# FFN phase, GpSimd base step: a one-element lead instruction ahead of each chain's scaled-base writes, with its constant and the raised setup count

A Trainium2 kernel in raw Bass, reviewed for correctness before it was run.

## The reference

~~~python
import numpy as np
import jax
import jax.numpy as jnp
def _softmax(x, axis=-1):
    return jax.nn.softmax(x, axis=axis)
def _gelu(x):
    return jax.nn.gelu(x, approximate=True)
def _silu(x):
    return jax.nn.silu(x)
def _sigmoid(x):
    return jax.nn.sigmoid(x)
def _layernorm(x, axis=-1, eps=1e-05):
    m = jnp.mean(x, axis=axis, keepdims=True)
    v = jnp.var(x, axis=axis, keepdims=True)
    return (x - m) / jnp.sqrt(v + eps)
def _scatter_add(tgt, idx, src, axis=0):
    return tgt.at[idx].add(src)
def _segment_sum(src, seg, n):
    return jax.ops.segment_sum(src, seg, n)
kernel_name = 'mk_hybrid_d1_jaxref_r4_30c344'
def setup_inputs(seed: int=0):
    np.random.seed(seed)
    _w = jnp.asarray
    def _L0_attn_a_setup():
        import math
        import jax, jax.numpy as jnp
        import numpy as np
        D_MODEL = 256
        D_STATE = 64
        BATCH = 8
        SEQLEN = 512
        def _reference_tuple_inner(x, log_Lam_real, Lam_imag, B_real, B_imag, C_real, C_imag, D, log_dt, W_out, b_out):
            B, L, H = x.shape
            N = log_Lam_real.shape[0]
            dt = jnp.exp(log_dt)
            Lam_r = -jnp.exp(log_Lam_real)
            mag = jnp.exp(Lam_r * dt)
            Lbar_r = mag * jnp.cos(Lam_imag * dt)
            Lbar_i = mag * jnp.sin(Lam_imag * dt)
            Bu_r = jnp.einsum('blh,nh->bln', x, dt * B_real)
            Bu_i = jnp.einsum('blh,nh->bln', x, dt * B_imag)
            def step(carry, bu):
                sr, si = carry
                bur, bui = bu
                nr = Lbar_r * sr - Lbar_i * si + bur
                ni = Lbar_r * si + Lbar_i * sr + bui
                return ((nr, ni), (nr, ni))
            sr0 = jnp.zeros((B, N), dtype=x.dtype)
            si0 = jnp.zeros((B, N), dtype=x.dtype)
            (sr, si), (SR, SI) = jax.lax.scan(step, (sr0, si0), (jnp.swapaxes(Bu_r, 0, 1), jnp.swapaxes(Bu_i, 0, 1)))
            y = jnp.einsum('lbn,hn->blh', SR, C_real) - jnp.einsum('lbn,hn->blh', SI, C_imag) + D * x
            out = y @ W_out.T + b_out
            return (out, (sr, si))
        key = jax.random.key(seed)
        ks = jax.random.split(key, 8)
        x = jax.random.normal(ks[0], (BATCH, SEQLEN, D_MODEL), dtype=jnp.float32)
        log_Lam_real = jnp.log(0.5 * jnp.ones((D_STATE,), dtype=jnp.float32))
        Lam_imag = math.pi * jnp.arange(D_STATE, dtype=jnp.float32)
        B_real = 0.02 * jax.random.normal(ks[1], (D_STATE, D_MODEL), dtype=jnp.float32)
        B_imag = 0.02 * jax.random.normal(ks[2], (D_STATE, D_MODEL), dtype=jnp.float32)
        C_real = 0.02 * jax.random.normal(ks[3], (D_MODEL, D_STATE), dtype=jnp.float32)
        C_imag = 0.02 * jax.random.normal(ks[4], (D_MODEL, D_STATE), dtype=jnp.float32)
        Dp = jnp.ones((D_MODEL,), dtype=jnp.float32)
        log_dt = jnp.zeros((1,), dtype=jnp.float32)
        W_out = 0.02 * jax.random.normal(ks[5], (D_MODEL, D_MODEL), dtype=jnp.float32)
        b_out = jnp.zeros((D_MODEL,), dtype=jnp.float32)
        return {'x': x, 'log_Lam_real': log_Lam_real, 'Lam_imag': Lam_imag, 'B_real': B_real, 'B_imag': B_imag, 'C_real': C_real, 'C_imag': C_imag, 'D': Dp, 'log_dt': log_dt, 'W_out': W_out, 'b_out': b_out}
    _L0_attn_a_in = _L0_attn_a_setup()
    def _L0_attn_b_setup():
        import jax, jax.numpy as jnp
        import numpy as np
        key = jax.random.key(seed)
        ks = jax.random.split(key, 5)
        B, T, C = (2, 512, 256)
        x = jax.random.normal(ks[0], (B, T, C), dtype=jnp.float32)
        Wqkv = jax.random.normal(ks[1], (C, 3 * C), dtype=jnp.float32) * C ** (-0.5)
        bqkv = jax.random.normal(ks[2], (3 * C,), dtype=jnp.float32) * 0.02
        Wproj = jax.random.normal(ks[3], (C, C), dtype=jnp.float32) * C ** (-0.5)
        bproj = jax.random.normal(ks[4], (C,), dtype=jnp.float32) * 0.02
        return {'x': x, 'Wqkv': Wqkv, 'bqkv': bqkv, 'Wproj': Wproj, 'bproj': bproj}
    _L0_attn_b_in = _L0_attn_b_setup()
    def _L0_ffn_setup():
        import jax, jax.numpy as jnp
        import numpy as np
        B, S, DIM = (4, 1024, 256)
        BASE_COUPLING = 0.1
        NUM_CYCLES = 3
        def _gelu(x):
            return jax.nn.gelu(x, approximate=False)
        def _coupling_net(h, w1, b1, w2, b2, w3, b3, w4, b4):
            h = _gelu(h @ w1 + b1)
            h = _gelu(h @ w2 + b2)
            h = _gelu(h @ w3 + b3)
            return jax.nn.sigmoid(h @ w4 + b4)
        def _global_net(h, w1, b1, w2, b2, w3, b3):
            h = _gelu(h @ w1 + b1)
            h = _gelu(h @ w2 + b2)
            return jax.nn.sigmoid(h @ w3 + b3)
        def _twist(x):
            o_r, o_i, p_r, p_i = jnp.split(x, 4, axis=-1)
            return jnp.concatenate([p_r, -p_i, -o_r, o_i], axis=-1)
        key = jax.random.key(seed)
        ks = jax.random.split(key, 9)
        d = DIM
        def w(k, fan_in, fan_out):
            return jax.random.normal(k, (fan_in, fan_out), dtype=jnp.float32) / np.sqrt(fan_in).astype(np.float32)
        inp = {'x': jax.random.normal(ks[0], (B, S, d), dtype=jnp.float32)}
        cn_dims = [(d, d), (d, d // 2), (d // 2, d // 4), (d // 4, 1)]
        for i, (a, b) in enumerate(cn_dims):
            inp[f'cn_w{i + 1}'] = w(ks[1 + i], a, b)
            inp[f'cn_b{i + 1}'] = jnp.zeros((b,), dtype=jnp.float32)
        gc_dims = [(d, d // 2), (d // 2, d // 4), (d // 4, 1)]
        for i, (a, b) in enumerate(gc_dims):
            inp[f'gc_w{i + 1}'] = w(ks[5 + i], a, b)
            inp[f'gc_b{i + 1}'] = jnp.zeros((b,), dtype=jnp.float32)
        inp['adaptive_range'] = jnp.full((1,), 0.2, dtype=jnp.float32)
        return inp
    _L0_ffn_in = _L0_ffn_setup()
    _d = {'L0_attn_a_x': _L0_attn_a_in['x'], 'L0_attn_a_log_Lam_real': _L0_attn_a_in['log_Lam_real'], 'L0_attn_a_Lam_imag': _L0_attn_a_in['Lam_imag'], 'L0_attn_a_B_real': _L0_attn_a_in['B_real'], 'L0_attn_a_B_imag': _L0_attn_a_in['B_imag'], 'L0_attn_a_C_real': _L0_attn_a_in['C_real'], 'L0_attn_a_C_imag': _L0_attn_a_in['C_imag'], 'L0_attn_a_D': _L0_attn_a_in['D'], 'L0_attn_a_log_dt': _L0_attn_a_in['log_dt'], 'L0_attn_a_W_out': _L0_attn_a_in['W_out'], 'L0_attn_a_b_out': _L0_attn_a_in['b_out'], 'L0_attn_b_Wqkv': _L0_attn_b_in['Wqkv'], 'L0_attn_b_bqkv': _L0_attn_b_in['bqkv'], 'L0_attn_b_Wproj': _L0_attn_b_in['Wproj'], 'L0_attn_b_bproj': _L0_attn_b_in['bproj'], 'L0_ffn_cn_w1': _L0_ffn_in['cn_w1'], 'L0_ffn_cn_b1': _L0_ffn_in['cn_b1'], 'L0_ffn_cn_w2': _L0_ffn_in['cn_w2'], 'L0_ffn_cn_b2': _L0_ffn_in['cn_b2'], 'L0_ffn_cn_w3': _L0_ffn_in['cn_w3'], 'L0_ffn_cn_b3': _L0_ffn_in['cn_b3'], 'L0_ffn_cn_w4': _L0_ffn_in['cn_w4'], 'L0_ffn_cn_b4': _L0_ffn_in['cn_b4'], 'L0_ffn_gc_w1': _L0_ffn_in['gc_w1'], 'L0_ffn_gc_b1': _L0_ffn_in['gc_b1'], 'L0_ffn_gc_w2': _L0_ffn_in['gc_w2'], 'L0_ffn_gc_b2': _L0_ffn_in['gc_b2'], 'L0_ffn_gc_w3': _L0_ffn_in['gc_w3'], 'L0_ffn_gc_b3': _L0_ffn_in['gc_b3'], 'L0_ffn_adaptive_range': _L0_ffn_in['adaptive_range']}
    _x0 = _d['L0_attn_a_x']
    _d['L0_attn_a_x'] = jax.random.normal(jax.random.fold_in(jax.random.key(seed), 1), (16, 1024, 256), dtype=_x0.dtype)
    del _x0
    return _d
def reference(L0_attn_a_x, L0_attn_a_log_Lam_real, L0_attn_a_Lam_imag, L0_attn_a_B_real, L0_attn_a_B_imag, L0_attn_a_C_real, L0_attn_a_C_imag, L0_attn_a_D, L0_attn_a_log_dt, L0_attn_a_W_out, L0_attn_a_b_out, L0_attn_b_Wqkv, L0_attn_b_bqkv, L0_attn_b_Wproj, L0_attn_b_bproj, L0_ffn_cn_w1, L0_ffn_cn_b1, L0_ffn_cn_w2, L0_ffn_cn_b2, L0_ffn_cn_w3, L0_ffn_cn_b3, L0_ffn_cn_w4, L0_ffn_cn_b4, L0_ffn_gc_w1, L0_ffn_gc_b1, L0_ffn_gc_w2, L0_ffn_gc_b2, L0_ffn_gc_w3, L0_ffn_gc_b3, L0_ffn_adaptive_range):
    def _L0_attn_a_ref(x, log_Lam_real, Lam_imag, B_real, B_imag, C_real, C_imag, D, log_dt, W_out, b_out):
        import math
        import jax, jax.numpy as jnp
        import numpy as np
        D_MODEL = 256
        D_STATE = 64
        BATCH = 8
        SEQLEN = 512
        def _reference_tuple_inner(x, log_Lam_real, Lam_imag, B_real, B_imag, C_real, C_imag, D, log_dt, W_out, b_out):
            B, L, H = x.shape
            N = log_Lam_real.shape[0]
            dt = jnp.exp(log_dt)
            Lam_r = -jnp.exp(log_Lam_real)
            mag = jnp.exp(Lam_r * dt)
            Lbar_r = mag * jnp.cos(Lam_imag * dt)
            Lbar_i = mag * jnp.sin(Lam_imag * dt)
            Bu_r = jnp.einsum('blh,nh->bln', x, dt * B_real)
            Bu_i = jnp.einsum('blh,nh->bln', x, dt * B_imag)
            def step(carry, bu):
                sr, si = carry
                bur, bui = bu
                nr = Lbar_r * sr - Lbar_i * si + bur
                ni = Lbar_r * si + Lbar_i * sr + bui
                return ((nr, ni), (nr, ni))
            sr0 = jnp.zeros((B, N), dtype=x.dtype)
            si0 = jnp.zeros((B, N), dtype=x.dtype)
            (sr, si), (SR, SI) = jax.lax.scan(step, (sr0, si0), (jnp.swapaxes(Bu_r, 0, 1), jnp.swapaxes(Bu_i, 0, 1)))
            y = jnp.einsum('lbn,hn->blh', SR, C_real) - jnp.einsum('lbn,hn->blh', SI, C_imag) + D * x
            out = y @ W_out.T + b_out
            return (out, (sr, si))
        return _reference_tuple_inner(x, log_Lam_real, Lam_imag, B_real, B_imag, C_real, C_imag, D, log_dt, W_out, b_out)[0]
    def _L0_attn_b_ref(x, Wqkv, bqkv, Wproj, bproj):
        import jax, jax.numpy as jnp
        import numpy as np
        B, T, C = x.shape
        n_head = 16
        hd = C // n_head
        x_proj = x @ Wqkv + bqkv
        q = x_proj[:, :, :C].reshape(B, n_head, T, hd)
        k = x_proj[:, :, C:2 * C].reshape(B, n_head, T, hd)
        v = x_proj[:, :, 2 * C:].reshape(B, n_head, T, hd)
        att = jnp.einsum('bhtd,bhsd->bhts', q, k) * (1.0 / jnp.sqrt(jnp.float32(hd)))
        causal = jnp.tril(jnp.ones((T, T), dtype=bool))
        att = jnp.where(causal, att, jnp.float32(-jnp.inf))
        att = jax.nn.softmax(att, axis=-1)
        y = att @ v
        y = jnp.transpose(y, (0, 2, 1, 3)).reshape(B, T, C)
        return y @ Wproj + bproj
    def _L0_ffn_ref(x, cn_w1, cn_b1, cn_w2, cn_b2, cn_w3, cn_b3, cn_w4, cn_b4, gc_w1, gc_b1, gc_w2, gc_b2, gc_w3, gc_b3, adaptive_range):
        import jax, jax.numpy as jnp
        import numpy as np
        B, S, DIM = (4, 1024, 256)
        BASE_COUPLING = 0.1
        NUM_CYCLES = 3
        def _gelu(x):
            return jax.nn.gelu(x, approximate=False)
        def _coupling_net(h, w1, b1, w2, b2, w3, b3, w4, b4):
            h = _gelu(h @ w1 + b1)
            h = _gelu(h @ w2 + b2)
            h = _gelu(h @ w3 + b3)
            return jax.nn.sigmoid(h @ w4 + b4)
        def _global_net(h, w1, b1, w2, b2, w3, b3):
            h = _gelu(h @ w1 + b1)
            h = _gelu(h @ w2 + b2)
            return jax.nn.sigmoid(h @ w3 + b3)
        def _twist(x):
            o_r, o_i, p_r, p_i = jnp.split(x, 4, axis=-1)
            return jnp.concatenate([p_r, -p_i, -o_r, o_i], axis=-1)
        global_context = x.mean(axis=1, keepdims=True)
        gf = _global_net(global_context, gc_w1, gc_b1, gc_w2, gc_b2, gc_w3, gc_b3)
        out = x
        for _ in range(NUM_CYCLES):
            tf = _coupling_net(out, cn_w1, cn_b1, cn_w2, cn_b2, cn_w3, cn_b3, cn_w4, cn_b4)
            combined = 0.7 * gf + 0.3 * tf
            coupling = BASE_COUPLING + adaptive_range * (combined - 0.5) * 2.0
            out = out + coupling * _twist(out)
        return out
    x = L0_attn_a_x
    x = x + _L0_attn_a_ref(_layernorm(x, axis=-1), L0_attn_a_log_Lam_real, L0_attn_a_Lam_imag, L0_attn_a_B_real, L0_attn_a_B_imag, L0_attn_a_C_real, L0_attn_a_C_imag, L0_attn_a_D, L0_attn_a_log_dt, L0_attn_a_W_out, L0_attn_a_b_out)
    x = x + _L0_ffn_ref(_layernorm(x, axis=-1), L0_ffn_cn_w1, L0_ffn_cn_b1, L0_ffn_cn_w2, L0_ffn_cn_b2, L0_ffn_cn_w3, L0_ffn_cn_b3, L0_ffn_cn_w4, L0_ffn_cn_b4, L0_ffn_gc_w1, L0_ffn_gc_b1, L0_ffn_gc_w2, L0_ffn_gc_b2, L0_ffn_gc_w3, L0_ffn_gc_b3, L0_ffn_adaptive_range)
    x = x + _L0_attn_b_ref(_layernorm(x, axis=-1), L0_attn_b_Wqkv, L0_attn_b_bqkv, L0_attn_b_Wproj, L0_attn_b_bproj)
    x = x + _L0_ffn_ref(_layernorm(x, axis=-1), L0_ffn_cn_w1, L0_ffn_cn_b1, L0_ffn_cn_w2, L0_ffn_cn_b2, L0_ffn_cn_w3, L0_ffn_cn_b3, L0_ffn_cn_w4, L0_ffn_cn_b4, L0_ffn_gc_w1, L0_ffn_gc_b1, L0_ffn_gc_w2, L0_ffn_gc_b2, L0_ffn_gc_w3, L0_ffn_gc_b3, L0_ffn_adaptive_range)
    return x
_drawn_inputs = setup_inputs
def setup_inputs(seed=0):
    import zlib
    import numpy as np
    out = dict(_drawn_inputs(seed))
    spreads = {'L0_attn_a_log_Lam_real': (-0.6931471824645996, 0.6),
     'L0_attn_a_D': (1.0, 0.2),
     'L0_attn_a_b_out': (0.0, 0.1),
     'L0_ffn_cn_b1': (0.0, 0.8),
     'L0_ffn_cn_b2': (0.0, 2.0),
     'L0_ffn_cn_b3': (0.0, 2.0),
     'L0_ffn_gc_b1': (0.0, 0.8),
     'L0_ffn_gc_b2': (0.0, 0.8)}
    factors = {'L0_attn_a_Lam_imag': 64.0,
     'L0_attn_a_B_real': 2.897,
     'L0_attn_a_B_imag': 2.896,
     'L0_attn_a_C_real': 2.882,
     'L0_attn_a_C_imag': 2.856,
     'L0_attn_b_bqkv': 8.0,
     'L0_attn_b_bproj': 5.972,
     'L0_ffn_cn_w1': 4.553,
     'L0_ffn_cn_w2': 4.775,
     'L0_ffn_cn_w3': 3.657,
     'L0_ffn_cn_w4': 4.124,
     'L0_ffn_gc_w1': 8.0,
     'L0_ffn_gc_w2': 8.0,
     'L0_ffn_gc_w3': 2.778}
    for name, (base, spread) in spreads.items():
        noise = np.random.default_rng([zlib.crc32(name.encode()), seed]).standard_normal(out[name].shape)
        drawn = base * np.exp(spread * noise) if base else spread * noise
        out[name] = jnp.asarray(drawn.astype(out[name].dtype))
    for name, factor in factors.items():
        out[name] = (out[name] * factor).astype(out[name].dtype)
    return out
~~~

## The kernel before

This version passed the check below.

Parts that the change does not touch are left out, as marked.

~~~python
from contextlib import ExitStack
import numpy as np
import concourse.bass as bass
from concourse import mybir
F32 = mybir.dt.float32
BF16 = mybir.dt.bfloat16
F32R = mybir.dt.float32r
I32 = mybir.dt.int32
ALU = mybir.AluOpType
ACT = mybir.ActivationFunctionType
AX = mybir.AxisListType
P = 128
D = 256
KT = D // P
L = 1024
CH = 512
TT = CH // P
NCH = L // CH
EPS = 1e-5
ROUND = 1.5 * 2.0 ** 23
TWO_PI = float(np.nextafter(np.float32(2 * np.pi), np.float32(0)))
class Chain:
# ... lines 23 to 40 left out
def ssm_phase(nc, sem, identf, x, x1, log_lam, lam_imag, b_real, b_imag, c_real, c_imag, d_skip, log_dt,
              w_out, b_out):
    N = log_lam.shape[0]
# ... lines 44 to 48 left out
    with ExitStack() as ctx:
        def sb(name, shape, dt=F32):
            return ctx.enter_context(nc.sbuf_tensor("ssm_" + name, shape, dt))
# ... lines 52 to 61 left out
        with ExitStack() as pre:
            def sbp(name, shape, dt=F32):
                return pre.enter_context(nc.sbuf_tensor("ssm_pre_" + name, shape, dt))
# ... lines 65 to 77 left out
            t_ps = pre.enter_context(nc.psum_tensor("ssm_pre_t", [P, 4, 512], F32))
            m_ps = pre.enter_context(nc.psum_tensor("ssm_pre_m", [P, 2, 512], F32))
# ... lines 80 to 220 left out
        var_eps = [sb(f"var_eps{k}", [P, TT]) for k in range(2)]
        carrier = sb("carrier", [1, 1])
        minus_half, eps = sb("minus_half", [P, TT]), sb("eps", [P, TT])
        u_cos, u_sin, u = sb("u_cos", [P, CH]), sb("u_sin", [P, CH]), sb("u", [P, CH])
# ... lines 225 to 227 left out
        turned_ps = ctx.enter_context(nc.psum_tensor("ssm_turned", [P, KT, CH], F32))
        bu_ps = [ctx.enter_context(nc.psum_tensor(f"ssm_bu{k}", [P, 2, CH], F32)) for k in range(2)]
        out_ps = ctx.enter_context(nc.psum_tensor("ssm_out", [P, TT, D], F32))
        x_loaded = [sem(f"ssm_x_loaded{k}") for k in range(2)]
        y_stored = [sem(f"ssm_y_stored{k}") for k in range(2)]
        (stats_done, moments_done, eps_added, rstd_ready, xn_ready, turned, xnT_ready, xnT_lo_ready, bu_ready, u_parts, u_ready,
         w_ready, w_turned, out_ready, xb_ready, y_ready, const_ready) = [sem("ssm_" + n) for n in (
             "stats_done", "moments_done", "eps_added", "rstd_ready", "xn_ready", "turned", "xnT_ready", "xnT_lo_ready", "bu_ready",
             "u_parts", "u_ready", "w_ready", "w_turned", "out_ready", "xb_ready", "y_ready", "const_ready")]
        n_steps = n_chunks // 2
        with nc.Block() as block:
# ... lines 239 to 262 left out
            def _(pool):
                nc.gpsimd.memset(eps[:, :], EPS).then_inc(const_ready, 1)
                nc.gpsimd.memset(minus_half[:, :], -0.5).then_inc(const_ready, 1)
                pool.wait_ge(const_ready, 2)
                def chunk(n, it, k, old):
                    pool.wait_ge(moments_done, n + 1)
# ... lines 269 to 287 left out
            def _(dve):
                def normalise(n, it, k, old):
# ... lines 290 to 295 left out
                    dve.wait_ge(stats_done, n + 1)
                    nc.vector.memset(carrier[:, :], 0.0)
                    for t in range(TT):
                        last = nc.vector.bn_aggr(moments[k][:, t, :], stats[k][:, t, :])
# ... lines 300 to 348 left out
                        scale(n + 2, k, True)
                    residual(n, it, k, old)
                slot(0, 0, 0, False, True)
                slot(1, 0, 1, False, True)
                with dve.Fori(1, n_steps - 1) as it:
                    for k in range(2):
                        slot(2 * it + k, it, k, True, True)
                it = n_steps - 1
                slot(2 * it, it, 0, True, False)
                residual(2 * it + 1, it, 1, True)
            @block.scalar
            def _(act):
                def evacuate(n, k, old):
                    act.wait_ge(turned, KT * n + 1)
                    if old:
                        act.wait_ge(out_ready, n - 1)
                    for f in range(KT):
                        if f:
                            act.wait_ge(turned, KT * n + f + 1)
                        nc.scalar.activation(xnT[k][:, f, :], turned_ps[:, f, :], ACT.Copy).then_inc(xnT_ready, 1)
                evacuate(0, 0, False)
                evacuate(1, 1, False)
                with act.Fori(1, n_steps) as it:
                    for k in range(2):
                        evacuate(2 * it + k, k, True)
            @block.tensor
            def _(pe):
                def turn(n, k, first):
                    pe.wait_ge(xn_ready, n + 1)
                    if not first:
                        pe.wait_ge(xnT_lo_ready, KT * n)
                    for f in range(KT):
                        for t in range(TT):
                            last = pe.transpose(turned_ps[:, f, t * P:(t + 1) * P], xn[k][:, t, f * P:(f + 1) * P],
                                                identf[:, :])
                        last.then_inc(turned, 1)
                def project(n, k, old):
                    for f in range(KT):
                        pe.wait_ge(xnT_ready, KT * n + f + 1)
                        if old and f == 0:
                            pe.wait_ge(u_parts, n - 1)
                        for m, parts in enumerate((bu_parts, bu_turned_parts)):
                            for i in range(2):
                                pe.matmul(bu_ps[k][:, m, :], parts[i][:, f, :], xnT[k][:, f, :],
                                          start=(f == 0 and i == 0), stop=False)
                    for f in range(KT):
                        pe.wait_ge(xnT_lo_ready, KT * n + f + 1)
                        for m, parts in enumerate((bu_parts, bu_turned_parts)):
                            last = pe.matmul(bu_ps[k][:, m, :], parts[0][:, f, :], xnT_lo[k][:, f, :],
                                             start=False, stop=(f == KT - 1))
                    last.then_inc(bu_ready, 1)
                def out(n, k, first):
                    if not first:
                        pe.wait_ge(y_ready, n)
                    pe.wait_ge(w_turned, n + 1)
                    for t in range(TT):
                        cols = slice(t * P, (t + 1) * P)
                        terms = [(xnT[k][:, f, cols], skip_parts[i][:, f, :]) for f in range(KT) for i in range(2)]
                        terms += [(xnT_lo[k][:, f, cols], skip_parts[0][:, f, :]) for f in range(KT)]
                        terms += [(w_cos[k][:, cols], out_cos_w[:, :]), (w_sin[k][:, cols], out_sin_w[:, :])]
                        for i, (lhs, rhs) in enumerate(terms):
                            last = pe.matmul(out_ps[:, t, :], lhs, rhs, start=(i == 0), stop=(i == len(terms) - 1))
                    last.then_inc(out_ready, 1)
                turn(0, 0, True)
                project(0, 0, False)
                def slot(n, k, first, old):
                    turn(n + 1, 1 - k, False)
                    project(n + 1, 1 - k, old or k == 1)
                    out(n, k, first)
                slot(0, 0, True, False)
                slot(1, 1, False, False)
                with pe.Fori(1, n_steps - 1) as it:
                    for k in range(2):
                        slot(2 * it + k, k, False, True)
                slot(2 * (n_steps - 1), 0, False, True)
                out(2 * (n_steps - 1) + 1, 1, False)
def ffn_semaphores(sem):
    names = ("stats_done moments_done eps_added rstd_ready std_ready z0_ready "
             "zT_turned zT_hi_ready zT_lo_ready uv_full uv_free "
             "turned h1_ready h2_done h2_ready h3_done h3_ready token_done token_ready "
             "global_done global_ready kappa_pos kappa_ready coupling_ready rotated "
             "prod_ready a_two_ready prods_ready b_pos_ready a_std_ready base_ready y_ready").split()
    return ([sem(f"ffn_x_loaded{c}") for c in range(2 * NCH)], [sem(f"ffn_y_stored{c}") for c in range(2 * NCH)],
            [sem("ffn_" + n) for n in names])
def ffn_phase(nc, sem, shared, start, name, identf, x1, x2, cn, gc, adaptive_range):
    HALF, QUARTER = D // 2, D // 4
    CHAINS = 2 * NCH
    SLOTS = 3 * CHAINS
    PAIRS = SLOTS // 2
    n_steps = x1.shape[0] // 2
    end = start + n_steps
    xs = x1.rearrange("b (c t p) d -> (b c) p t d", c=NCH, p=P)
    ys = x2.rearrange("b (c t p) d -> (b c) p t d", c=NCH, p=P)
    cn_w1, cn_b1, cn_w2, cn_b2, cn_w3, cn_b3, cn_w4, cn_b4 = cn
    gc_w1, gc_b1, gc_w2, gc_b2, gc_w3, gc_b3 = gc
    with ExitStack() as ctx:
        def sb(n, shape, dt=F32):
            return ctx.enter_context(nc.sbuf_tensor(name + n, shape, dt))
        def psum(n, shape):
            return ctx.enter_context(nc.psum_tensor(name + n, shape, F32))
        def sems(names):
            return [sem(name + n) for n in names.split()]
        w1, w2, w3 = sb("w1", [P, KT, D]), sb("w2", [P, KT, P]), sb("w3", [P, 64])
        w4 = sb("w4", [P, 2])
        g1w, g2w, g3w = sb("g1w", [P, KT, P]), sb("g2w", [P, 64]), sb("g3w", [64, P])
        g3col = sb("g3col", [64, 1])
        b1, b2, b3 = sb("b1", [P, KT]), sb("b2", [P, 1]), sb("b3", [P, 1])
        gb1, gb2 = sb("gb1", [P, 1]), sb("gb2", [64, 1])
        half_bias = sb("half_bias", [P, 2])
        b4_half, gb3_half = half_bias[:, 0:1], half_bias[:, 1:2]
        ar = sb("ar", [P, 1])
        ar_cols = sb("ar_cols", [P, 3])
        eps, minus_half = sb("eps", [P, TT]), sb("minus_half", [P, TT])
        ones2, minus_ones2 = sb("ones2", [P, TT, 2]), sb("minus_ones2", [P, TT, 2])
        carrier = sb("carrier", [1, 1])
        xt = [sb(f"x{c}", [P, TT, D]) for c in range(CHAINS)]
        z0 = [[sb(f"z{s}_{c}", [P, TT, D]) for c in range(CHAINS)] for s in range(2)]
        y = [sb(f"y{c}", [P, TT, D]) for c in range(CHAINS)]
        uv0_of_0 = [sb(f"uv0_0_{s}", [P, TT, 2 * D]) for s in range(2)]
        uv0_of = [None] + [sb(f"uv0_{c}", [P, TT, 2 * D]) for c in range(1, CHAINS)]
        uv1 = [sb(f"uv1_{c}", [P, TT, 2 * D]) for c in range(CHAINS)]
        wuv_hi, wuv_lo = sb("wuv_hi", [P, KT, 2 * D], F32R), sb("wuv_lo", [P, KT, 2 * D], F32R)
        zT_hi, zT_lo = sb("zT_hi", [P, KT, CH], F32R), sb("zT_lo", [P, KT, CH], F32R)
        h1 = [sb(f"h1_{k}", [P, KT, CH]) for k in range(2)]
        h2 = [sb(f"h2_{k}", [P, CH]) for k in range(2)]
        h3 = sb("h3", [P, CH])
        stats = [sb(f"stats{k}", [P, TT, 6]) for k in range(2)]
        moments = [[sb(f"moments{s}_{c}", [P, TT, 2]) for c in range(CHAINS)] for s in range(2)]
        std = [[sb(f"std{s}_{c}", [P, TT]) for c in range(CHAINS)] for s in range(2)]
        var_eps = sb("var_eps", [P, TT])
        rstd = [sb(f"rstd{c}", [P, TT]) for c in range(CHAINS)]
        tanh_token = sb("tanh_token", [P, TT, 2])
        c_pos = [[sb(f"c_pos{i}_{j}", [P, TT, 2]) for j in range(2)] for i in range(3)]
        c_neg = [sb(f"c_neg{j}", [P, TT, 2]) for j in range(2)]
        a_two, b_two = [[sb(f"{n}{j}", [P, TT, 2]) for j in range(2)] for n in ("a_two", "b_two")]
        b_pos, b_neg = [[sb(f"{n}{j}", [P, TT, 2]) for j in range(2)] for n in ("b_pos", "b_neg")]
        a_std = [sb(f"a_std{j}", [P, TT, 2]) for j in range(2)]
        prod, prod_a, prod_b, a_three = [sb(n, [P, TT, 2]) for n in ("prod", "prod_a", "prod_b", "a_three")]
        sums = sb("sums", [P, CHAINS, KT])
        g1, g2 = sb("g1", [P, 1]), sb("g2", [64, 1])
        tanh_global = sb("tanh_global", [P, 2])
        kappa = sb("kappa", [P, 2, 2])
        zT_ps = psum("zTp", [P, CH])
        uv_ps = [psum(f"uvp{k}", [P, 2 * D]) for k in range(2)]
        turned_ps = psum("turned", [P, KT, CH])
        h2_ps, h3_ps, token_ps = psum("h2p", [P, 512]), psum("h3p", [P, 512]), psum("tp", [P, 512])
        global_ps = token_ps[:, 256:260]
        x_loaded, y_stored, counted = shared
        (stats_done, moments_done, eps_added, rstd_ready, std_ready, z0_ready,
         zT_turned, zT_hi_ready, zT_lo_ready, uv_full, uv_free,
         turned, h1_ready, h2_done, h2_ready, h3_done, h3_ready, token_done, token_ready,
         global_done, global_ready, kappa_pos, kappa_ready, coupling_ready, rotated,
         prod_ready, a_two_ready, prods_ready, b_pos_ready, a_std_ready, base_ready, y_ready) = counted
        loaded, const_ready, weights_rounded, weights_ready = sems("loaded const_ready weights_rounded weights_ready")
        def column(v, n=P):
            return v.rearrange("(n a) -> n a", a=1) if n == v.shape[0] else \
                v.rearrange("(n a) -> n a", a=1).to_broadcast([n, 1])
        def uv0(s, c):
            return uv0_of_0[s] if c == 0 else uv0_of[c]
        def prepared_in(m):
            return m // 2 - 1 if 2 <= m <= 9 else None
        def steps(run):
            run(start, 0, True, False, False)
            run(start + 1, 1, False, False, False)
            def both(i):
                run(2 * i, 0, False, False, False)
                run(2 * i + 1, 1, False, False, False)
            return both, (lambda: run(end - 2, 0, False, True, False)), (lambda: run(end - 1, 1, False, True, True))
        loads = [
            (w1[:, :, :], cn_w1.rearrange("(k p) n -> p k n", p=P)),
            (w2[:, :, :], cn_w2.rearrange("(k p) n -> p k n", p=P)),
            (w3[:, :], cn_w3), (w4[0:64, 0:1], cn_w4), (w4[64:P, 1:2], cn_w4),
            (g1w[:, :, :], gc_w1.rearrange("(k p) n -> p k n", p=P)),
            (g2w[:, :], gc_w2), (g3col[:, :], gc_w3),
            (b1[:, :], cn_b1.rearrange("(k p) -> p k", p=P)),
            (b2[:, :], column(cn_b2)), (b3[0:64, :], column(cn_b3, 64)), (b3[64:P, :], column(cn_b3, 64)),
            (gb1[:, :], column(gc_b1)), (gb2[:, :], column(gc_b2, 64)),
            (b4_half, column(cn_b4)), (gb3_half, column(gc_b3)), (ar[:, :], column(adaptive_range)),
        ]
        with nc.Block() as block:
            @block.sync
            def _(sp):
                def load(it, c):
                    sp.wait_ge(z0_ready, CHAINS * (it - 1) + c + 1)
                    sp.dma_start(xt[c][:, :, :], xs[CHAINS * (it - start) + c]).then_inc(x_loaded[c], 16)
                def store(it, c):
                    sp.wait_ge(y_ready, CHAINS * it + c + 1)
                    sp.dma_start(ys[CHAINS * (it - start) + c], y[c][:, :, :]).then_inc(y_stored[c], 16)
                with nc.allow_non_contiguous_dma(reason="a few short columns, once"):
                    for c in range(CHAINS):
                        sp.dma_start(xt[c][:, :, :], xs[c]).then_inc(x_loaded[c], 16)
                        if c == 0:
                            sp.wait_ge(const_ready, 5)
                            for dst, src in loads:
                                sp.dma_start(dst, src).then_inc(loaded, 16)
                for c in range(CHAINS):
                    load(start + 1, c)
                def step(it, s, first, second_last, last):
                    more = not second_last
                    if more:
                        load(it + 2, 0)
                    if not first:
                        store(it - 1, 2)
                        store(it - 1, 3)
                    if more:
                        for c in range(1, CHAINS):
                            load(it + 2, c)
                    store(it, 0)
                    store(it, 1)
                both, before_last, at_last = steps(step)
                with sp.Fori(start // 2 + 1, end // 2 - 1) as i:
                    both(i)
                before_last()
                at_last()
                store(end - 1, 2)
                store(end - 1, 3)
                for c in range(CHAINS):
                    sp.wait_ge(y_stored[c], 16 * end)
            @block.gpsimd
            def _(pool):
                g = nc.gpsimd
                g.memset(eps[:, :], EPS).then_inc(const_ready, 1)
                g.memset(minus_half[:, :], -0.5).then_inc(const_ready, 1)
                g.memset(ones2[:, :, :], 1.0).then_inc(const_ready, 1)
                g.memset(minus_ones2[:, :, :], -1.0).then_inc(const_ready, 1)
                g.memset(w4[:, :], 0.0).then_inc(const_ready, 1)
                pool.wait_ge(const_ready, 5)
                def rstds(it, s, c):
                    n = CHAINS * it + c
                    pool.wait_ge(moments_done, n + 1)
                    g.tensor_tensor(var_eps[:, :], moments[s][c][:, :, 1], eps[:, :], ALU.add).then_inc(eps_added, 1)
                    pool.wait_ge(eps_added, n + 1)
                    g.tensor_tensor(rstd[c][:, :], var_eps[:, :], minus_half[:, :], ALU.pow).then_inc(rstd_ready, 1)
                    pool.wait_ge(rstd_ready, n + 1)
                    g.tensor_tensor(std[s][c][:, :], var_eps[:, :], rstd[c][:, :], ALU.mult).then_inc(std_ready, 1)
                    pool.wait_ge(std_ready, n + 1)
                def after_two(it, j):
                    pool.wait_ge(coupling_ready, PAIRS * it + 2 + j + 1)
                    one, two = c_pos[0][j], c_pos[1][j]
                    g.tensor_tensor(b_two[j][:, :, :], one[:, :, :], two[:, :, :], ALU.add)
                    g.tensor_tensor(prod[:, :, :], one[:, :, :], two[:, :, :], ALU.mult).then_inc(prod_ready, 1)
                    pool.wait_ge(prod_ready, 2 * it + j + 1)
                    g.tensor_tensor(a_two[j][:, :, :], ones2[:, :, :], prod[:, :, :], ALU.subtract).then_inc(a_two_ready, 1)
                    pool.wait_ge(a_two_ready, 2 * it + j + 1)
                def base(it, s, j):
                    n = 2 * it + j
                    pool.wait_ge(coupling_ready, PAIRS * it + 4 + j + 1)
                    three = c_pos[2][j]
                    g.tensor_tensor(prod_a[:, :, :], three[:, :, :], b_two[j][:, :, :], ALU.mult)
                    g.tensor_tensor(prod_b[:, :, :], three[:, :, :], a_two[j][:, :, :], ALU.mult).then_inc(prods_ready, 1)
                    pool.wait_ge(prods_ready, n + 1)
                    g.tensor_tensor(a_three[:, :, :], a_two[j][:, :, :], prod_a[:, :, :], ALU.subtract)
                    g.tensor_tensor(b_pos[j][:, :, :], b_two[j][:, :, :], prod_b[:, :, :], ALU.add).then_inc(b_pos_ready, 1)
                    pool.wait_ge(b_pos_ready, n + 1)
                    for k in range(2):
                        g.tensor_tensor(a_std[j][:, :, k], a_three[:, :, k], std[s][2 * j + k][:, :], ALU.add)
                    g.tensor_tensor(b_neg[j][:, :, :], b_pos[j][:, :, :], minus_ones2[:, :, :], ALU.mult).then_inc(a_std_ready, 1)
                    pool.wait_ge(a_std_ready, n + 1)
                    for k in range(2):
                        c = 2 * j + k
                        if not isinstance(it, int) or it > start:
                            pool.wait_ge(y_stored[c], 16 * it)
                        for t in range(TT):
                            last = g.tensor_scalar(y[c][:, t, :], z0[s][c][:, t, :], a_std[j][:, t, k:k + 1],
                                                   moments[s][c][:, t, 0:1], ALU.mult, ALU.add)
                        last.then_inc(base_ready, 1)
                def step(it, s, first, second_last, last):
                    if not last:
                        rstds(it + 1, 1 - s, 0)
                        rstds(it + 1, 1 - s, 1)
                    if not first:
                        base(it - 1, 1 - s, 1)
                    if not last:
                        rstds(it + 1, 1 - s, 2)
                        rstds(it + 1, 1 - s, 3)
                    after_two(it, 0)
                    after_two(it, 1)
                    base(it, s, 0)
                for c in range(CHAINS):
                    rstds(start, 0, c)
                both, before_last, at_last = steps(step)
                with pool.Fori(start // 2 + 1, end // 2 - 1) as i:
                    both(i)
                before_last()
                at_last()
                base(end - 1, 1, 1)
            @block.vector
            def _(dve):
                v = nc.vector
                def measure(it, s, c):
                    n = CHAINS * it + c
                    dve.wait_ge(x_loaded[c], 16 * it + 16)
                    for t in range(TT):
                        last = v.bn_stats(stats[c % 2][:, t, :], xt[c][:, t, :])
                    last.then_inc(stats_done, 1)
                    dve.wait_ge(stats_done, n + 1)
                    v.memset(carrier[:, :], 0.0)
                    for t in range(TT):
                        last = v.bn_aggr(moments[s][c][:, t, :], stats[c % 2][:, t, :])
                    last.then_inc(moments_done, 1)
                def normalise(it, s, c):
                    dve.wait_ge(rstd_ready, CHAINS * it + c + 1)
                    for t in range(TT):
                        last = v.tensor_scalar(z0[s][c][:, t, :], xt[c][:, t, :], moments[s][c][:, t, 0:1],
                                               rstd[c][:, t:t + 1], ALU.subtract, ALU.mult)
                    last.then_inc(z0_ready, 1)
                def low(it, c, f):
                    dve.wait_ge(zT_hi_ready, KT * (CHAINS * it + c) + f + 1)
                    v.tensor_tensor(zT_lo[:, f, :], zT_ps[:, :], zT_hi[:, f, :], ALU.subtract).then_inc(zT_lo_ready, 1)
                def couple(it, p):
                    g, i, j = PAIRS * it + p, p // 2, p % 2
                    if i == 0:
                        dve.wait_ge(global_ready, 3 * (2 * it + j + 1))
                        v.tensor_scalar(kappa[:, j, 0:1], tanh_global[:, j:j + 1], ar_cols[:, 2:3], 0.1, ALU.mult,
                                        ALU.add).then_inc(kappa_pos, 1)
                        dve.wait_ge(kappa_pos, 2 * it + j + 1)
                        v.tensor_scalar(kappa[:, j, 1:2], kappa[:, j, 0:1], -1.0, None,
                                        ALU.mult).then_inc(kappa_ready, 1)
                        dve.wait_ge(kappa_ready, 2 * it + j + 1)
                    dve.wait_ge(token_ready, g + 1)
                    if i == 0:
                        v.tensor_scalar(c_neg[j][:, :, :], tanh_token[:, :, :], ar_cols[:, 1:2], kappa[:, j, 1:2],
                                        ALU.mult, ALU.add)
                    v.tensor_scalar(c_pos[i][j][:, :, :], tanh_token[:, :, :], ar_cols[:, 0:1], kappa[:, j, 0:1],
                                    ALU.mult, ALU.add).then_inc(coupling_ready, 1)
                    dve.wait_ge(coupling_ready, g + 1)
                def rotate(s, m):
                    i, c, k, j = m // CHAINS, m % CHAINS, m % 2, m // 2 % 2
                    old, new = (uv0(s, c), uv1[c]) if i == 0 else (uv1[c], uv1[c])
                    for t in range(TT):
                        last = v.scalar_tensor_tensor(out=new[:, t, 0:D], in0=old[:, t, D:2 * D],
                                                      scalar=c_pos[i][j][:, t, k:k + 1], in1=old[:, t, 0:D],
                                                      op0=ALU.mult, op1=ALU.add)
                    last.then_inc(rotated, 1)
                def rotate_other(s, c):
                    k, j = c % 2, c // 2
                    old = uv0(s, c)
                    for t in range(TT):
                        last = v.scalar_tensor_tensor(out=uv1[c][:, t, D:2 * D], in0=old[:, t, 0:D],
                                                      scalar=c_neg[j][:, t, k:k + 1], in1=old[:, t, D:2 * D],
                                                      op0=ALU.mult, op1=ALU.add)
                    last.then_inc(rotated, 1)
                def finish(it, s, c):
                    k, j = c % 2, c // 2
                    dve.wait_ge(base_ready, CHAINS * it + c + 1)
                    for t in range(TT):
                        z = z0[s][c][:, t, :].rearrange("p (q d) -> p q d", q=4)
                        out = y[c][:, t, :].rearrange("p (q d) -> p q d", q=4)
                        v.scalar_tensor_tensor(out=out[:, 0:4:3, :], in0=z[:, 2:0:-1, :], scalar=b_pos[j][:, t, k:k + 1],
                                               in1=out[:, 0:4:3, :], op0=ALU.mult, op1=ALU.add)
                        last = v.scalar_tensor_tensor(out=out[:, 1:3, :], in0=z[:, 3::-3, :],
                                                      scalar=b_neg[j][:, t, k:k + 1], in1=out[:, 1:3, :],
                                                      op0=ALU.mult, op1=ALU.add)
                    last.then_inc(y_ready, 1)
                def behind(it, s, p):
                    couple(it, p)
                    c = 2 * (p % 2)
                    if p < 2:
                        rotate(s, c)
                        rotate(s, c + 1)
                        rotate_other(s, c)
                        rotate_other(s, c + 1)
                    elif p < 4:
                        rotate(s, CHAINS + c)
                        rotate(s, CHAINS + c + 1)
                    else:
                        finish(it, s, c)
                        finish(it, s, c + 1)
                def step(it, s, first, second_last, last):
                    for m in range(SLOTS):
                        c = prepared_in(m)
                        if c is not None and not last:
                            low(it + 1, c, m % 2)
                        if not last:
                            if m == 0:
                                measure(it + 1, 1 - s, 0)
                                measure(it + 1, 1 - s, 1)
# ... lines 726 to 995 left out
def attention_phase(nc, sem, identf, identb, x2, x3, wqkv, bqkv, wproj, bproj, qk_scratch, v_scratch):
    HD = 16
    HT = 64
    BT = P // HD
    NBLK = HT // BT
    HALF_T = HT // 2
    PARTS = 3
    PAIRS_Q, PAIRS_K = (0, 0, 0, 1, 1, 2), (0, 1, 2, 0, 1, 0)
    PARTS_R = (0, 0), (1, 0), (0, 1)
    KROWS = HD * len(PAIRS_Q)
    STEPS, UNITS1, UNITS2 = 40, 9, 10
    NB = x2.shape[0]
    S1_BANKS, A_BANKS = 3, 1
    SCALE = 1.0 / np.sqrt(HD)
# ... lines 1010 to 1016 left out
    ROWS_AT = [(12, 14), (20, 22), (29, 31), (37, 39)]
    PROJECT_AT = [0, 2, 4, 6, 8, 10, 16, 18]
    PREPARE_AT = 28
    LAY_OUT_AT, LAY_OUT_RATE, PIECES = (18, 34), 2, 8
    NORM_AT = {0: (8, 14), 1: (31, 35), 2: (8, 14), 3: (8, 14)}
    FINISH_AT = [(2, 6), (9, 13), (16, 20), (23, 27)]
    A_OFF, A_TOTAL, A_PROLOGUE = (0, 16, 24, 40), 48, 16
    B_OFF, B_TOTAL, B_SKIPPED = (0, 10, 12, 14), 16, 10
# ... lines 1025 to 1034 left out
    with ExitStack() as ctx:
        def sb(n, shape, dt=F32):
            return ctx.enter_context(nc.sbuf_tensor("att_" + n, shape, dt))
        def psum(n, shape):
            return ctx.enter_context(nc.psum_tensor("att_" + n, shape, F32))
# ... lines 1040 to 1065 left out
        eps, minus_half = sb("eps", [P, TT]), sb("minus_half", [P, TT])
        carrier = sb("carrier", [1, 1])
        row_max = [sb(f"row_max{k}", [P, NBLK]) for k in range(2)]
        max_lo = [sb(f"max_lo{k}", [P, NBLK // 2]) for k in range(2)]
# ... lines 1070 to 1078 left out
        rows_moved = [sem(f"att_rows_moved{k}") for k in range(2)]
        (loaded, xnT_lo_ready, const_ready, zeroed, weights_ready, stats_done, moments_done, eps_added, rstd_ready, xn_ready,
         a_full, a_free, rest_ready, middle_ready, parts_ready, v_ready, q_stored, k_stored, v_stored,
         stack_staged, q_laid_out, k_laid_out, mask_made, mask_ready, s1_full, s1_free,
         row_maxima, row_max_ready, neg_hi_ready, neg_ready, s2_full, exp_done, pv_done, o_free, b_full,
         b_free, recip_ready, bias_added) = [sem("att_" + n) for n in (
             "loaded xnT_lo_ready const_ready zeroed weights_ready stats_done moments_done eps_added rstd_ready xn_ready "
             "a_full a_free rest_ready middle_ready parts_ready v_ready q_stored k_stored v_stored stack_staged q_laid_out k_laid_out mask_made mask_ready s1_full s1_free "
             "row_maxima row_max_ready neg_hi_ready neg_ready s2_full exp_done pv_done o_free b_full "
# ... lines 1088 to 1104 left out
        N_STACK, N_V = len(PAIRS_Q), BT
# ... lines 1106 to 1118 left out
        with nc.Block() as block:
# ... lines 1120 to 1181 left out
            def _(pool):
                g = nc.gpsimd
                g.memset(eps[:, :], EPS).then_inc(const_ready, 1)
                g.memset(minus_half[:, :], -0.5).then_inc(const_ready, 1)
                for s in range(2):
                    g.memset(vs[s][:, :, HD:32], 0.0).then_inc(zeroed, 1)
# ... lines 1188 to 1191 left out
                for s in range(2):
                    g.memset(vs[s][:, :, HD:HD + 1], 1.0).then_inc(const_ready, 1)
                for k, sign in enumerate((1, -1)):
                    m = mask_raw[k][:, :].rearrange("p (c t) -> p c t", c=HD)
                    g.affine_select(out=m, in_=m, pattern=[[-sign, HD], [-sign * HD, BT]], compare_op=ALU.is_ge,
                                    fill=-1e30, base=0, channel_multiplier=sign).then_inc(mask_made, 1)
                pool.wait_ge(const_ready, 4)
                def rstds(hb):
                    pool.wait_ge(moments_done, hb + 1)
# ... lines 1201 to 1252 left out
            def _(dve):
                v = nc.vector
                def prepare(hb, s, turn):
# ... lines 1256 to 1259 left out
                    dve.wait_ge(stats_done, hb + 1)
                    v.memset(carrier[:, :], 0.0)
                    for t in range(TT):
                        last = v.bn_aggr(moments[:, t, :], stats[:, t, :])
# ... lines 1264 to 1366 left out
                dve.wait_ge(loaded, 16 * len(loads))
                dve.wait_ge(const_ready, 4)
                v.memset(ks[0][KROWS:P, :], 1.0)
                v.memset(ks[1][KROWS:P, :], 1.0).then_inc(k_laid_out, 32)
                v.memset(carrier[:, :], 0.0).then_inc(b_free, B_SKIPPED)
                v.tensor_scalar(b_qk[:, 0:2], b_raw[:, 0:2], SCALE, None, ALU.mult)
                v.tensor_copy(b_qk[:, 2:4], b_raw[:, 2:4])
# ... lines 1374 to 1643 left out
def mixed_layer(nc, ins, out):
    x, ssm, attention = ins[0], ins[1:11], ins[11:15]
    coupling, global_context, adaptive_range = ins[15:23], ins[23:29], ins[29]
    x1, x2, x3 = [nc.dram_tensor(n, x.shape, F32).ap() for n in ("x1", "x2", "x3")]
    qk_scratch = nc.dram_tensor("qk_scratch", (NCH, 2, 3, D, CH), BF16).ap()
    v_scratch = nc.dram_tensor("v_scratch", (NCH, CH * 16, 16), F32).ap()
    with ExitStack() as ctx:
        def sem(name):
            return ctx.enter_context(nc.semaphore(name))
        identf = ctx.enter_context(nc.sbuf_tensor("identf", [P, P], F32))
        identb = ctx.enter_context(nc.sbuf_tensor("identb", [P, P], BF16))
# ... lines 1655 to 1660 left out
_INS = ["L0_attn_a_x", "L0_attn_a_log_Lam_real", "L0_attn_a_Lam_imag", "L0_attn_a_B_real", "L0_attn_a_B_imag",
# ... lines 1662 to 1666 left out
def kernel(**inputs):
# ... lines 1668 to 1673 left out
    for name in _INS:
        a = _np.ascontiguousarray(inputs[name])
        arrays[f"in_{name}_dram"] = a
        args.append(nc.dram_tensor(f"in_{name}_dram", a.shape, _mybir.dt.from_np(a.dtype), kind="ExternalInput").ap())
    shape = inputs["L0_attn_a_x"].shape
    out = nc.dram_tensor("out_0_dram", shape, _mybir.dt.float32, kind="ExternalOutput").ap()
# ... lines 1680 to 1683 left out
~~~

## The change

The change puts a very small GpSimd instruction in front of the four `tensor_scalar` instructions that write each chain's base term into `y[c]`. The DVE code already places a `carrier` memset after a wait, and this gives the Pool queue a similar cheap instruction to take the wait on `y_stored`. It multiplies a `[1, 1]` tile of ones by itself into a `[1, 1]` scratch tile that nobody reads. The ones are set during setup, and the setup count on `const_ready` rises from 5 to 6.

~~~diff
--- before.py
+++ after.py
@@ -459,9 +459,9 @@
         ar = sb("ar", [P, 1])
         ar_cols = sb("ar_cols", [P, 3])
         eps, minus_half = sb("eps", [P, TT]), sb("minus_half", [P, TT])
         ones2, minus_ones2 = sb("ones2", [P, TT, 2]), sb("minus_ones2", [P, TT, 2])
-        carrier = sb("carrier", [1, 1])
+        carrier, base_carrier, base_ones = sb("carrier", [1, 1]), sb("base_carrier", [1, 1]), sb("base_ones", [1, 1])
         xt = [sb(f"x{c}", [P, TT, D]) for c in range(CHAINS)]
         z0 = [[sb(f"z{s}_{c}", [P, TT, D]) for c in range(CHAINS)] for s in range(2)]
         y = [sb(f"y{c}", [P, TT, D]) for c in range(CHAINS)]
         uv0_of_0 = [sb(f"uv0_0_{s}", [P, TT, 2 * D]) for s in range(2)]
@@ -537,9 +537,9 @@
                 with nc.allow_non_contiguous_dma(reason="a few short columns, once"):
                     for c in range(CHAINS):
                         sp.dma_start(xt[c][:, :, :], xs[c]).then_inc(x_loaded[c], 16)
                         if c == 0:
-                            sp.wait_ge(const_ready, 5)
+                            sp.wait_ge(const_ready, 6)
                             for dst, src in loads:
                                 sp.dma_start(dst, src).then_inc(loaded, 16)
                 for c in range(CHAINS):
                     load(start + 1, c)
@@ -571,9 +571,10 @@
                 g.memset(minus_half[:, :], -0.5).then_inc(const_ready, 1)
                 g.memset(ones2[:, :, :], 1.0).then_inc(const_ready, 1)
                 g.memset(minus_ones2[:, :, :], -1.0).then_inc(const_ready, 1)
                 g.memset(w4[:, :], 0.0).then_inc(const_ready, 1)
-                pool.wait_ge(const_ready, 5)
+                g.memset(base_ones[:, :], 1.0).then_inc(const_ready, 1)
+                pool.wait_ge(const_ready, 6)
                 def rstds(it, s, c):
                     n = CHAINS * it + c
                     pool.wait_ge(moments_done, n + 1)
                     g.tensor_tensor(var_eps[:, :], moments[s][c][:, :, 1], eps[:, :], ALU.add).then_inc(eps_added, 1)
@@ -607,8 +608,9 @@
                     for k in range(2):
                         c = 2 * j + k
                         if not isinstance(it, int) or it > start:
                             pool.wait_ge(y_stored[c], 16 * it)
+                        g.tensor_tensor(base_carrier[:, :], base_ones[:, :], base_ones[:, :], ALU.mult)
                         for t in range(TT):
                             last = g.tensor_scalar(y[c][:, t, :], z0[s][c][:, t, :], a_std[j][:, t, k:k + 1],
                                                    moments[s][c][:, t, 0:1], ALU.mult, ALU.add)
                         last.then_inc(base_ready, 1)
~~~

## The check

The check is the build for the chip, then a run in the instruction-level simulator with its race detector on. The run must end, and the outputs must be finite and agree with the reference within bounds. The ways it can end:

A. it passes
B. a data race: two accesses to the same memory (SBUF, PSUM or DRAM) that nothing orders, a PSUM bank conflict among them
C. a semaphore race: a wait that different increments can meet, or an increment or clear that is not ordered with a wait and can change what the wait sees
D. deadlock or hang: instructions wait on each other for ever, whether the build finds the cycle, the simulator stops, or the run times out
E. NaN or inf turns up in an output or on the way
F. wrong values: finite, but they differ from the reference by more than the check allows
G. a read of memory that was never written or still holds another tile's data, or an access out of bounds
H. the build refuses the kernel: no space, an operand or instruction that the hardware rules do not allow, or a check of the builder such as low-precision accumulation
I. the chip stops the program with an error

## The review, before the run

**`base_carrier`, the only buffer now written repeatedly.** Its sole writer is `g.tensor_tensor(base_carrier[:, :], base_ones[:, :], base_ones[:, :], ALU.mult)`, and it has no reader. The question is therefore whether each write is ordered after the one before it.

- *Across calls of `base`:* safe. Before the next carrier, Pool waits on `prods_ready`, `b_pos_ready` and `a_std_ready`. Later Pool instructions in the same queue raise these. The kernel already relies on such a count covering everything issued earlier, since only the last of four `tensor_scalar`s raises `base_ready`.
- *Inside one call:* k = 0 issues the carrier and then four `tensor_scalar`s, the last with `.then_inc(base_ready, 1)`. Then k = 1 issues the carrier again.
  - Pool never waits on `base_ready`; DVE does, in `finish`.
  - The only wait between the two carriers is `pool.wait_ge(y_stored[c], 16 * it)` with c = 2j+1. A store DMA of the previous trip raises it, and that store does not depend on this trip's k = 0 carrier.
  - At `it == start` in the first phase call, where `start` is a Python integer, even that wait is left out.
  - The carrier has no increment of its own. Two writes to the same four bytes thus have program order between them and no semaphore edge, once per `base` call, from the first one on.

**Does program order on one engine suffice?** The surrounding code suggests not.

- `rstds` ends with a wait on `std_ready`, which keeps the next write of `var_eps` behind its last Pool reader.
- `after_two` waits on `a_two_ready` before `prod` is written again.
- `measure` alternates `stats[c % 2]`, so `bn_stats` never overwrites what an unwaited `bn_aggr` still reads.
- In attention, Pool's `vs` memsets raise `zeroed` before an overlapping Pool memset writes column `HD`. The lines that would hold the wait are left out.
- Each DVE `memset(carrier)` follows a fresh `stats_done` wait, raised by an instruction issued after the previous carrier. The new carrier lacks that property at k = 1.

The Trainium skill's GPSIMD Engine Reference says that completion gates only what waits on the instruction's semaphore and does not hold back the next Pool instruction. Both writes fall on partition 0, hence on one Q7 core, so silicon would probably order them. The value is 1.0 either way. A detector that wants a happens-before edge would still report a write-write race.

**`base_ones`.** Pool's memset is the sixth increment of `const_ready`, and `pool.wait_ge(const_ready, 6)` precedes every use. There is no uninitialised read.

**`const_ready` counts.** There are six memsets with six increments, all from Pool in queue order. SP's wait is also 6, so the `w4` zeroing is still complete before its DMAs. A wait of 5 in the omitted lines would still be met in order. No cycle arises, because Pool's setup waits on nothing else.

**`y[c]`, `a_std`, `moments`, `z0`.** Their waits and increments are unchanged. The carrier adds no increment, so `base_ready` still rises by four per trip.

**Loop trips.** The carrier lies inside `base` and changes no trip-dependent semaphore value.

**Space.** The FFN tiles come to roughly 180 KiB per partition. Two `[1, 1]` tiles add a few bytes, or a few tens if padded, against about 208 KiB usable. No PSUM is touched.

**Legality.** The carrier is an fp32 `tensor_tensor` on GpSimd with SBUF operands starting at partition 0, the same kind as its neighbours.

**Numerics.** 1 × 1 goes to a tile nobody reads, so no output value can change.

The k = 0 to k = 1 rewrite of `base_carrier` deserves the least trust. The case for a pass is that the detector accepts in-order writes by one engine.

A 0.33, B 0.60, C 0.01, D 0.01, E 0.005, F 0.01, G 0.01, H 0.02, I 0.005.

Forecast: B

## The result

The version failed with a data race.

~~~text
RaceCondition: Single-core race (core 0)
WRITE(ffn1_base_carrier) without proper synchronization with prior op WRITE(ffn1_base_carrier) which is Pool instruction #160, but this WRITE is only synchronized with Pool instructions through #159.
Prior Instruction I-1424 :  PL TensorTensor wait:S[ffn_a_std_ready]>=1 out=[dt.float32@ffn1_base_carrier_set:[[1, 1], [1, 1]]] in=[dt.float32@ffn1_base_ones_set:[[1, 1], [1, 1]], dt.float32@ffn1_base_ones_set:[[1, 1], [1, 1]]] op=AluOpType.mult 
Current Instruction I-1429 :  PL TensorTensor out=[dt.float32@ffn1_base_carrier_set:[[1, 1], [1, 1]]] in=[dt.float32@ffn1_base_ones_set:[[1, 1], [1, 1]], dt.float32@ffn1_base_ones_set:[[1, 1], [1, 1]]] op=AluOpType.mult 
~~~

## The repair

A later version passed the same check. Against the failing version:

~~~diff
--- before.py
+++ after.py
@@ -454,19 +454,19 @@
         g3col = sb("g3col", [64, 1])
         b1, b2, b3 = sb("b1", [P, KT]), sb("b2", [P, 1]), sb("b3", [P, 1])
         gb1, gb2 = sb("gb1", [P, 1]), sb("gb2", [64, 1])
         half_bias = sb("half_bias", [P, 2])
         b4_half, gb3_half = half_bias[:, 0:1], half_bias[:, 1:2]
         ar = sb("ar", [P, 1])
         ar_cols = sb("ar_cols", [P, 3])
         eps, minus_half = sb("eps", [P, TT]), sb("minus_half", [P, TT])
         ones2, minus_ones2 = sb("ones2", [P, TT, 2]), sb("minus_ones2", [P, TT, 2])
-        carrier, base_carrier, base_ones = sb("carrier", [1, 1]), sb("base_carrier", [1, 1]), sb("base_ones", [1, 1])
+        carrier, base_carrier, base_ones = sb("carrier", [1, 1]), sb("base_carrier", [1, CHAINS]), sb("base_ones", [1, 1])
         xt = [sb(f"x{c}", [P, TT, D]) for c in range(CHAINS)]
         z0 = [[sb(f"z{s}_{c}", [P, TT, D]) for c in range(CHAINS)] for s in range(2)]
         y = [sb(f"y{c}", [P, TT, D]) for c in range(CHAINS)]
         uv0_of_0 = [sb(f"uv0_0_{s}", [P, TT, 2 * D]) for s in range(2)]
         uv0_of = [None] + [sb(f"uv0_{c}", [P, TT, 2 * D]) for c in range(1, CHAINS)]
         uv1 = [sb(f"uv1_{c}", [P, TT, 2 * D]) for c in range(CHAINS)]
         wuv_hi, wuv_lo = sb("wuv_hi", [P, KT, 2 * D], F32R), sb("wuv_lo", [P, KT, 2 * D], F32R)
         zT_hi, zT_lo = sb("zT_hi", [P, KT, CH], F32R), sb("zT_lo", [P, KT, CH], F32R)
         h1 = [sb(f"h1_{k}", [P, KT, CH]) for k in range(2)]
@@ -603,19 +603,19 @@
                     pool.wait_ge(b_pos_ready, n + 1)
                     for k in range(2):
                         g.tensor_tensor(a_std[j][:, :, k], a_three[:, :, k], std[s][2 * j + k][:, :], ALU.add)
                     g.tensor_tensor(b_neg[j][:, :, :], b_pos[j][:, :, :], minus_ones2[:, :, :], ALU.mult).then_inc(a_std_ready, 1)
                     pool.wait_ge(a_std_ready, n + 1)
                     for k in range(2):
                         c = 2 * j + k
                         if not isinstance(it, int) or it > start:
                             pool.wait_ge(y_stored[c], 16 * it)
-                        g.tensor_tensor(base_carrier[:, :], base_ones[:, :], base_ones[:, :], ALU.mult)
+                        g.tensor_tensor(base_carrier[:, c:c + 1], base_ones[:, :], base_ones[:, :], ALU.mult)
                         for t in range(TT):
                             last = g.tensor_scalar(y[c][:, t, :], z0[s][c][:, t, :], a_std[j][:, t, k:k + 1],
                                                    moments[s][c][:, t, 0:1], ALU.mult, ALU.add)
                         last.then_inc(base_ready, 1)
                 def step(it, s, first, second_last, last):
                     if not last:
                         rstds(it + 1, 1 - s, 0)
                         rstds(it + 1, 1 - s, 1)
                     if not first:
~~~

## Which parts matter

Each of these was run through the same check:

- only the part of the repair at lines 463 to 463 (from `carrier, base_carrier, base_ones = sb("carrier", [1, 1]), sb("base_car`) of the failing version: was refused by the build ("AssertionError: tensor_tensor free size mismatch: AP[0] has 4 elements per partition, AP[1] has 1 elements per partition /   line 631, in _: both, before_last, at_last = steps(step) /   line 511, in steps: run(start, 0, True, False, False)")
- only the part of the repair at lines 612 to 612 (from `g.tensor_tensor(base_carrier[:, :], base_ones[:, :], base_ones[:, :], `) of the failing version: was refused by the build ("IndexError: slice (Some(1), Some(2), None) for dimension 1 is out of range [0, 1] for [1, 1] /   line 631, in _: both, before_last, at_last = steps(step) /   line 511, in steps: run(start, 0, True, False, False)")

## Why

**The fault.** The added line `g.tensor_tensor(base_carrier[:, :], base_ones[:, :], base_ones[:, :], ALU.mult)` stands inside `for k in range(2):` in `base`. One call of `base` therefore writes the same four bytes twice. The line has no `.then_inc`, so no wait can name its completion directly.

**Order of events in the reported call.**

1. `b_neg` is written with `.then_inc(a_std_ready, 1)`.
2. `pool.wait_ge(a_std_ready, n + 1)` follows. The message shows this wait attached to the prior instruction as `wait:S[ffn_a_std_ready]>=1`.
3. With `n = 2 * it + j`, the value 1 means `it` = 0 and `j` = 0. This is the first `base` call of `ffn1`.
4. At `k` = 0 the carrier writes `ffn1_base_carrier`. This is I-1424, Pool instruction #160.
5. Four `tensor_scalar` instructions write `y[0]`, one for each `t` in `range(TT)`, and the last raises `base_ready`. Pool never waits on `base_ready`.
6. At `k` = 1, `if not isinstance(it, int) or it > start:` is false, because `it` is the integer `start`. No wait on `y_stored` is issued.
7. The carrier writes the same bytes again. This is I-1429, printed with no wait.

The numbers agree. I-1424 to I-1429 is one carrier, four `tensor_scalar`s and the next carrier. The last wait Pool took covers the instruction that raised `a_std_ready`, the one just before #160. Hence the message says "only synchronized with Pool instructions through #159". For these two Pool writes the detector did not count program order alone as synchronisation.

**Later trips.** There the wait `pool.wait_ge(y_stored[c], 16 * it)` does stand before the second carrier. It is met by a store of the trip before, which does not depend on the carrier just issued. By the code it would not order the two writes either; this is not run, since the check stopped at the first pair.

**Between calls.** Between one `base` call and the next, Pool waits on counts that later Pool instructions raise, such as `prods_ready`, `b_pos_ready` and `a_std_ready`. The same bytes may safely be written again there.

**The repair.** The tile becomes `sb("base_carrier", [1, CHAINS])` and the instruction writes `base_carrier[:, c:c + 1]`. With `c = 2 * j + k`, the two writes of one call go to different columns. A column is written again only on the next trip, behind the waits named above. This cures the race rather than hiding it, because no two unordered writes share bytes any more.

Both lines are needed and neither stands alone. With the wider tile only, the build refused `base_carrier[:, :]` of 4 elements against 1. With the column index only, it refused slice 1 to 2 of a `[1, 1]` tile, which is `c` = 1. These runs show that the two lines are a single change. The repair has no other lines. `base_ones` and the count of 6 on `const_ready` have no part in the fault and stay as they were.

**Not settled.** No run shows whether an increment on the carrier with a Pool wait on it before the next would also pass.

## On a chip

Harm on a chip is unlikely: both writes store 1.0 in the same bytes and the kernel never reads `base_carrier`, so no output could change whatever their order. That rests on the code; the Trainium skill's GPSIMD Engine Reference adds that partitions 0 to 15 belong to one Q7 core, which takes up the next instruction once its share of the last is finished. No chip run is shown.

## The review in hindsight

The forecast was right, for the reason the run reports. The deciding step was to look at the scratch tile that nobody reads and ask what orders its second write: "Two writes to the same four bytes thus have program order between them and no semaphore edge, once per `base` call, from the first one on." The message names exactly that pair, in the first call.

Separating rewrites across calls, which intervening Pool waits order, from the rewrite between `k` = 0 and `k` = 1 found the place. Comparing it with the DVE `carrier` in `measure`, where each memset follows a fresh `stats_done` wait, showed which property was missing.

Two small flaws: the missing `y_stored` wait is tied to "the first phase call", but the condition `it > start` drops it at `it == start` of any phase call whose `start` is an integer. The review also says that each DVE `memset(carrier)` follows a fresh `stats_done` wait, yet the one in `attention_phase` with `.then_inc(b_free, B_SKIPPED)` follows waits on `loaded` and `const_ready`.

## What to carry to other kernels

When a dummy or lead instruction is added inside a loop, treat its scratch output as a real buffer: find the previous write to the same bytes and the wait that orders the two. The race detector run here did not accept program order alone between two Pool writes, even for a tile that is never read. A wait placed between the two writes helps only if what raises it is the first write itself or is ordered behind it. Giving each pass of the inner loop its own column removes the overlap inside one call; the wait that orders the next reuse of each column still has to be found.
